# A change to a kernel

A Trainium2 kernel in raw Bass. Each change is traced through the code before it is run; then its result is given, and at the end why.

## The reference

~~~python
import numpy as np
import jax
import jax.numpy as jnp
def _softmax(x, axis=-1):
    return jax.nn.softmax(x, axis=axis)
def _gelu(x):
    return jax.nn.gelu(x, approximate=True)
def _silu(x):
    return jax.nn.silu(x)
def _sigmoid(x):
    return jax.nn.sigmoid(x)
def _layernorm(x, axis=-1, eps=1e-05):
    m = jnp.mean(x, axis=axis, keepdims=True)
    v = jnp.var(x, axis=axis, keepdims=True)
    return (x - m) / jnp.sqrt(v + eps)
def _scatter_add(tgt, idx, src, axis=0):
    return tgt.at[idx].add(src)
def _segment_sum(src, seg, n):
    return jax.ops.segment_sum(src, seg, n)
kernel_name = 'mk_cond_resid_d1_seqx_r4_102d6b'
def setup_inputs(seed: int=0):
    np.random.seed(seed)
    _w = jnp.asarray
    def _rec_inputs():
        import jax
        import jax.numpy as jnp
        _rk = jax.random.key(seed)
        x = -7.109e-05 + 0.9999 * jax.random.normal(jax.random.fold_in(_rk, 1), (64, 64, 512), jnp.float32)
        _lenS = 64 - jax.random.randint(jax.random.fold_in(_rk, 7), (64,), 0, max(1, 64 // 4) + 1, jnp.int32)
        _lenS2 = 64 - jax.random.randint(jax.random.fold_in(_rk, 8), (64,), 0, max(1, 64 // 4) + 1, jnp.int32)
        itok_B_1_198 = jax.random.randint(jax.random.fold_in(_rk, 11), (64,), 1, 199, jnp.int32)
        return (x, itok_B_1_198)
    x, itok_B_1_198 = _rec_inputs()
    def _L0_cond_setup():
        import jax, jax.numpy as jnp
        import numpy as np
        B, C, T = (128, 64, 512)
        S, D = (200, 64)
        key = jax.random.key(seed)
        k1, k2, k3 = jax.random.split(key, 3)
        x = jax.random.normal(k1, (B, C, T), dtype=jnp.float32)
        conditions = jax.random.randint(k2, (B,), 0, S, dtype=jnp.int64)
        weights = jax.random.normal(k3, (S, C, D), dtype=jnp.float32) / jnp.sqrt(jnp.float32(C))
        return {'x': x, 'conditions': conditions, 'weights': weights}
    _L0_cond_all = _L0_cond_setup()
    _L0_cond_in = {k: v for k, v in _L0_cond_all.items() if k in ('weights',)}
    del _L0_cond_all
    return {'x': x, 'itok_B_1_198': itok_B_1_198, 'L0_cond_weights': _L0_cond_in['weights']}
def reference(x, itok_B_1_198, L0_cond_weights):
    import jax
    import jax.numpy as jnp
    def _L0_cond_ref(x, conditions, weights):
        import jax, jax.numpy as jnp
        import numpy as np
        B, C, T = (128, 64, 512)
        S, D = (200, 64)
        w = weights[conditions]
        return jnp.einsum('bct,bcd->bdt', x, w)
    x = x + _L0_cond_ref(x, itok_B_1_198, L0_cond_weights)
    return x
_drawn_inputs = setup_inputs
def setup_inputs(seed=0):
    import zlib
    import numpy as np
    out = dict(_drawn_inputs(seed))
    spreads = {}
    factors = {}
    for name, (base, spread) in spreads.items():
        noise = np.random.default_rng([zlib.crc32(name.encode()), seed]).standard_normal(out[name].shape)
        drawn = base * np.exp(spread * noise) if base else spread * noise
        out[name] = jnp.asarray(drawn.astype(out[name].dtype))
    for name, factor in factors.items():
        out[name] = (out[name] * factor).astype(out[name].dtype)
    return out
~~~

## The kernel

This version passes the check below.

~~~python
import concourse.bass as bass
from concourse import mybir
from contextlib import ExitStack
PAIR = 2
def conditioned_residual_kernel(nc: bass.Bass, x: bass.AP, conditions: bass.AP, table: bass.AP, out: bass.AP):
    fp32 = mybir.dt.float32
    i32 = mybir.dt.int32
    ALU = mybir.AluOpType
    P, PAIRS, T = x.shape
    C = D = P // PAIR
    Q = 32
    K = C // Q
    TURNS = PAIRS // 4
    SETS = 2
    LAST = TURNS - 1
    TILED = TURNS // 2
    ctx = ExitStack()
    with ctx:
        def sbuf(name, shape, dtype):
            return ctx.enter_context(nc.sbuf_tensor(name, shape, dtype))
        def semaphore(name):
            return ctx.enter_context(nc.semaphore(name))
        x_sb = sbuf("x_sb", [P, PAIRS, T], fp32)
        y_sb = sbuf("y_sb", [P, PAIRS, T], fp32)
        condition = sbuf("condition", [1, PAIR, Q], i32)
        row_along = sbuf("row_along", [1, PAIR, K, Q], fp32)
        one = sbuf("one", [1, 1], fp32)
        piece = sbuf("piece", [P, K], fp32)
        table_row = sbuf("table_row", [P, 1], i32)
        gathered = sbuf("gathered", [P, D * Q], fp32)
        w_all = sbuf("w_all", [P, D, PAIRS], fp32)
        w_diag = sbuf("w_diag", [P, PAIRS - 4 * TILED, PAIR * D], fp32)
        product = [[ctx.enter_context(nc.psum_tensor(f"product{s}_{h}", [P, 2, T], fp32)) for h in range(PAIR)]
                   for s in range(SETS)]
        x_loaded = [semaphore(f"x_loaded{turn}") for turn in range(TURNS)]
        condition_loaded = semaphore("condition_loaded")
        one_set = semaphore("one_set")
        rows_along = semaphore("rows_along")
        rows_spread = semaphore("rows_spread")
        pieces_set = semaphore("pieces_set")
        rows_known = semaphore("rows_known")
        w_gathered = semaphore("w_gathered")
        identity_added = semaphore("identity_added")
        w_ready = semaphore("w_ready")
        w_zeroed = semaphore("w_zeroed")
        w_placed = semaphore("w_placed")
        multiplied = semaphore("multiplied")
        moved_by_act = semaphore("moved_by_act")
        moved_by_dve = semaphore("moved_by_dve")
        stored = semaphore("stored")
        block = ctx.enter_context(nc.Block())
        def halves(h):
            return slice(h * C, (h + 1) * C)
        def pairs_of(turn):
            return slice(4 * turn, 4 * turn + 4)
        def round_of(turn, j):
            return slice(4 * turn + 2 * j, 4 * turn + 2 * j + 2)
        @block.sync
        def _(sp):
            for turn in range(TURNS):
                sp.dma_start(x_sb[:, pairs_of(turn), :], x[:, pairs_of(turn), :]).then_inc(x_loaded[turn], 16)
            for turn in range(LAST):
                sp.wait_ge(moved_by_act, turn + 1)
                sp.wait_ge(moved_by_dve, turn + 1)
                sp.dma_start(out[:, pairs_of(turn), :], y_sb[:, pairs_of(turn), :]).then_inc(stored, 16)
            for j in range(2):
                sp.wait_ge(moved_by_act, TURNS + j)
                sp.wait_ge(moved_by_dve, TURNS + j)
                sp.dma_start(out[:, round_of(LAST, j), :], y_sb[:, round_of(LAST, j), :]).then_inc(stored, 16)
            sp.wait_ge(stored, 16 * (TURNS + 1))
        @block.scalar
        def _(act):
            act.dma_start(condition[:, :, :], conditions).then_inc(condition_loaded, 16)
            for turn in range(TURNS):
                if turn < TILED:
                    later = slice(4 * turn, 4 * turn + 4)
                    act.wait_ge(w_ready, 1)
                    for h in range(PAIR):
                        nc.scalar.copy(w_diag[halves(h), later, h * D:(h + 1) * D],
                                       w_all[halves(h), :, pairs_of(TILED + turn)].rearrange("p d n -> p n d")
                                       ).then_inc(w_placed, 1)
                if turn < LAST:
                    act.wait_ge(multiplied, turn + 1)
                    nc.scalar.copy(y_sb[:, 4 * turn:4 * turn + 2, :], product[turn % SETS][0][:, :, :]
                                   ).then_inc(moved_by_act, 1)
            for j in range(2):
                act.wait_ge(multiplied, TURNS + j)
                nc.scalar.copy(y_sb[:, 4 * LAST + 2 * j, :], product[LAST % SETS][j][:, 0, :]).then_inc(moved_by_act, 1)
        @block.gpsimd
        def _(pool):
            for q in range(P // Q):
                nc.gpsimd.memset(piece[q * Q:(q + 1) * Q, 0:1], float(1 - q % K)).then_inc(pieces_set, 1)
            pool.wait_ge(pieces_set, 2 * (P // Q))
            nc.gpsimd.memset(w_diag[halves(1), :, 0:D], 0.0).then_inc(w_zeroed, 1)
            pool.wait_ge(rows_known, 1)
            nc.gpsimd.indirect_dma_start(gathered[:, :], None, table,
                                         bass.IndirectOffsetOnAxis(ap=table_row[:, 0:1], axis=0)
                                         ).then_inc(w_gathered, 16)
        @block.tensor
        def _(pe):
            pe.wait_ge(one_set, 1)
            pe.wait_ge(rows_along, K)
            nc.tensor.matmul(product[0][0][:, 0, 0:1], row_along[:, :, :, :].rearrange("one h k n -> one (h k n)"),
                             one[:, :], start=True, stop=True).then_inc(rows_spread, 1)
            pe.wait_ge(w_ready, 1)
            for turn in range(TURNS):
                pe.wait_ge(x_loaded[turn], 16)
                if turn >= SETS:
                    pe.wait_ge(moved_by_act, turn - SETS + 1)
                    pe.wait_ge(moved_by_dve, turn - SETS + 1)
                if turn == TILED:
                    pe.wait_ge(w_zeroed, 2)
                if turn >= TILED:
                    pe.wait_ge(w_placed, PAIR * (turn - TILED + 1))
                for j in range(2):
                    for g in range(2):
                        n = 4 * turn + 2 * j + g
                        if turn >= TILED:
                            product_of = nc.tensor.matmul(product[turn % SETS][j][:, g, :], w_diag[:, n - 4 * TILED, :],
                                                          x_sb[:, n, :], start=True, stop=True)
                            continue
                        for h in range(PAIR):
                            product_of = nc.tensor.matmul(product[turn % SETS][h][halves(g), j, :],
                                                          w_all[halves(h), :, n], x_sb[halves(h), n, :],
                                                          start=True, stop=True)
                    if turn == LAST or j == 1:
                        product_of.then_inc(multiplied, 1)
        @block.vector
        def _(dve):
            nc.vector.memset(w_diag[halves(0), :, D:PAIR * D], 0.0).then_inc(w_zeroed, 1)
            nc.vector.memset(one[:, :], 1.0).then_inc(one_set, 1)
            for q in range(P // Q):
                nc.vector.memset(piece[q * Q:(q + 1) * Q, 1:2], float(q % K)).then_inc(pieces_set, 1)
            dve.wait_ge(condition_loaded, 16)
            for k in range(K):
                nc.vector.tensor_scalar(row_along[:, :, k, :], condition[:, :, :], float(K), float(k), ALU.mult, ALU.add
                                        ).then_inc(rows_along, 1)
            dve.wait_ge(rows_spread, 1)
            nc.vector.tensor_copy(table_row[:, :], product[0][0][:, 0, 0:1]).then_inc(rows_known, 1)
            dve.wait_ge(w_gathered, 16)
            diagonal = bass.AP(gathered, 0, [[D * Q, P], [Q + 1, Q], [Q * Q, K]])
            nc.vector.tensor_tensor(diagonal, diagonal, piece[:, :].unsqueeze(1).to_broadcast([P, Q, K]), ALU.add
                                    ).then_inc(identity_added, 1)
            dve.wait_ge(identity_added, 1)
            nc.vector.transpose(w_all[:, :, :], gathered[:, :].rearrange("p (d c) -> p d c", d=D)
                                ).then_inc(w_ready, 1)
            for turn in range(LAST):
                dve.wait_ge(multiplied, turn + 1)
                nc.vector.tensor_copy(y_sb[:, 4 * turn + 2:4 * turn + 4, :], product[turn % SETS][1][:, :, :]
                                      ).then_inc(moved_by_dve, 1)
            for j in range(2):
                dve.wait_ge(multiplied, TURNS + j)
                nc.vector.tensor_copy(y_sb[:, 4 * LAST + 2 * j + 1, :], product[LAST % SETS][j][:, 1, :]
                                      ).then_inc(moved_by_dve, 1)
def kernel(x, itok_B_1_198, L0_cond_weights):
    import numpy as np
    import concourse.bacc as bacc
    from concourse.bass_utils import run_bass_kernel_spmd
    nc = bacc.Bacc("TRN2", target_bir_lowering=False, num_devices=1)
    B, C, T = x.shape
    S, _, D = L0_cond_weights.shape
    Q = 32
    x_laid = np.asarray(x).reshape(B // PAIR, PAIR, C, T).transpose(1, 2, 0, 3).reshape(PAIR * C, B // PAIR, T)
    table = np.asarray(L0_cond_weights).reshape(S, C // Q, Q, D).transpose(0, 1, 3, 2).reshape(S * (C // Q), D * Q)
    arrays = {"x": np.ascontiguousarray(x_laid),
              "conditions": np.ascontiguousarray(np.asarray(itok_B_1_198).reshape(1, B // PAIR, PAIR).transpose(0, 2, 1)),
              "weights": np.ascontiguousarray(table)}
    args = [nc.dram_tensor(name, a.shape, mybir.dt.from_np(a.dtype), kind="ExternalInput").ap()
            for name, a in arrays.items()]
    out = nc.dram_tensor("out", x_laid.shape, mybir.dt.float32, kind="ExternalOutput").ap()
    conditioned_residual_kernel(nc, *args, out)
    result = run_bass_kernel_spmd(nc, [arrays], core_ids=[0])
    laid = np.asarray(result.results[0]["out"])
    tiled = laid[:, :B // 4].reshape(2, D, B // 16, PAIR, 2, T).transpose(2, 4, 0, 3, 1, 5).reshape(B // 2, D, T)
    whole = laid[:, B // 4:].reshape(PAIR, D, B // 4, T).transpose(2, 0, 1, 3).reshape(B // 2, D, T)
    return np.concatenate([tiled, whole])
~~~

## The check

Each version is built for the chip and then run in the instruction-level simulator with its race detector on. The run must end, and the outputs must be finite and agree with the reference within bounds. A version can fail by a data race, a semaphore race, a deadlock, NaN or inf, wrong values, a read of memory that it has not written, or a refusal by the build. The simulator fills memory that was never written with NaN and refuses most reads of bytes that still belong to an earlier tile.

## Change 1, to the kernel above

~~~diff
--- before.py
+++ after.py
@@ -25,6 +25,7 @@
         condition = sbuf("condition", [1, PAIR, Q], i32)
         row_along = sbuf("row_along", [1, PAIR, K, Q], fp32)
         one = sbuf("one", [1, 1], fp32)
+        zero = sbuf("zero", [P, 1], fp32)
         piece = sbuf("piece", [P, K], fp32)
         table_row = sbuf("table_row", [P, 1], i32)
         gathered = sbuf("gathered", [P, D * Q], fp32)
@@ -35,6 +36,7 @@
         x_loaded = [semaphore(f"x_loaded{turn}") for turn in range(TURNS)]
         condition_loaded = semaphore("condition_loaded")
         one_set = semaphore("one_set")
+        zero_set = semaphore("zero_set")
         rows_along = semaphore("rows_along")
         rows_spread = semaphore("rows_spread")
         pieces_set = semaphore("pieces_set")
@@ -43,7 +45,8 @@
         identity_added = semaphore("identity_added")
         w_ready = semaphore("w_ready")
         w_zeroed = semaphore("w_zeroed")
-        w_placed = semaphore("w_placed")
+        w_placed_by_act = semaphore("w_placed_by_act")
+        w_placed_by_dve = semaphore("w_placed_by_dve")
         multiplied = semaphore("multiplied")
         moved_by_act = semaphore("moved_by_act")
         moved_by_dve = semaphore("moved_by_dve")
@@ -57,7 +60,9 @@
             return slice(4 * turn + 2 * j, 4 * turn + 2 * j + 2)
         @block.sync
         def _(sp):
-            for turn in range(TURNS):
+            for part in (slice(0, P // 8), slice(P // 8, P)):
+                sp.dma_start(x_sb[part, pairs_of(0), :], x[part, pairs_of(0), :]).then_inc(x_loaded[0], 16)
+            for turn in range(1, TURNS):
                 sp.dma_start(x_sb[:, pairs_of(turn), :], x[:, pairs_of(turn), :]).then_inc(x_loaded[turn], 16)
             for turn in range(LAST):
                 sp.wait_ge(moved_by_act, turn + 1)
@@ -71,14 +76,17 @@
         @block.scalar
         def _(act):
             act.dma_start(condition[:, :, :], conditions).then_inc(condition_loaded, 16)
+            act.wait_ge(zero_set, 1)
+            for h in range(PAIR):
+                nc.scalar.copy(w_diag[halves(h), :, (1 - h) * D:(2 - h) * D],
+                               zero[halves(h), :].unsqueeze(2).to_broadcast([C, PAIRS - 4 * TILED, D])
+                               ).then_inc(w_zeroed, 1)
+            act.wait_ge(w_ready, 1)
             for turn in range(TURNS):
                 if turn < TILED:
-                    later = slice(4 * turn, 4 * turn + 4)
-                    act.wait_ge(w_ready, 1)
-                    for h in range(PAIR):
-                        nc.scalar.copy(w_diag[halves(h), later, h * D:(h + 1) * D],
-                                       w_all[halves(h), :, pairs_of(TILED + turn)].rearrange("p d n -> p n d")
-                                       ).then_inc(w_placed, 1)
+                    nc.scalar.copy(w_diag[halves(0), pairs_of(turn), 0:D],
+                                   w_all[halves(0), :, pairs_of(TILED + turn)].rearrange("p d n -> p n d")
+                                   ).then_inc(w_placed_by_act, 1)
                 if turn < LAST:
                     act.wait_ge(multiplied, turn + 1)
                     nc.scalar.copy(y_sb[:, 4 * turn:4 * turn + 2, :], product[turn % SETS][0][:, :, :]
@@ -90,8 +98,6 @@
         def _(pool):
             for q in range(P // Q):
                 nc.gpsimd.memset(piece[q * Q:(q + 1) * Q, 0:1], float(1 - q % K)).then_inc(pieces_set, 1)
-            pool.wait_ge(pieces_set, 2 * (P // Q))
-            nc.gpsimd.memset(w_diag[halves(1), :, 0:D], 0.0).then_inc(w_zeroed, 1)
             pool.wait_ge(rows_known, 1)
             nc.gpsimd.indirect_dma_start(gathered[:, :], None, table,
                                          bass.IndirectOffsetOnAxis(ap=table_row[:, 0:1], axis=0)
@@ -104,14 +110,15 @@
                              one[:, :], start=True, stop=True).then_inc(rows_spread, 1)
             pe.wait_ge(w_ready, 1)
             for turn in range(TURNS):
-                pe.wait_ge(x_loaded[turn], 16)
+                pe.wait_ge(x_loaded[turn], 32 if turn == 0 else 16)
                 if turn >= SETS:
                     pe.wait_ge(moved_by_act, turn - SETS + 1)
                     pe.wait_ge(moved_by_dve, turn - SETS + 1)
                 if turn == TILED:
                     pe.wait_ge(w_zeroed, 2)
                 if turn >= TILED:
-                    pe.wait_ge(w_placed, PAIR * (turn - TILED + 1))
+                    pe.wait_ge(w_placed_by_act, turn - TILED + 1)
+                    pe.wait_ge(w_placed_by_dve, turn - TILED + 1)
                 for j in range(2):
                     for g in range(2):
                         n = 4 * turn + 2 * j + g
@@ -127,7 +134,7 @@
                         product_of.then_inc(multiplied, 1)
         @block.vector
         def _(dve):
-            nc.vector.memset(w_diag[halves(0), :, D:PAIR * D], 0.0).then_inc(w_zeroed, 1)
+            nc.vector.memset(zero[:, :], 0.0).then_inc(zero_set, 1)
             nc.vector.memset(one[:, :], 1.0).then_inc(one_set, 1)
             for q in range(P // Q):
                 nc.vector.memset(piece[q * Q:(q + 1) * Q, 1:2], float(q % K)).then_inc(pieces_set, 1)
@@ -137,6 +144,7 @@
                                         ).then_inc(rows_along, 1)
             dve.wait_ge(rows_spread, 1)
             nc.vector.tensor_copy(table_row[:, :], product[0][0][:, 0, 0:1]).then_inc(rows_known, 1)
+            dve.wait_ge(pieces_set, 2 * (P // Q))
             dve.wait_ge(w_gathered, 16)
             diagonal = bass.AP(gathered, 0, [[D * Q, P], [Q + 1, Q], [Q * Q, K]])
             nc.vector.tensor_tensor(diagonal, diagonal, piece[:, :].unsqueeze(1).to_broadcast([P, Q, K]), ALU.add
@@ -144,7 +152,12 @@
             dve.wait_ge(identity_added, 1)
             nc.vector.transpose(w_all[:, :, :], gathered[:, :].rearrange("p (d c) -> p d c", d=D)
                                 ).then_inc(w_ready, 1)
+            dve.wait_ge(w_ready, 1)
             for turn in range(LAST):
+                if turn < TILED:
+                    nc.vector.tensor_copy(w_diag[halves(1), pairs_of(turn), D:PAIR * D],
+                                          w_all[halves(1), :, pairs_of(TILED + turn)].rearrange("p d n -> p n d")
+                                          ).then_inc(w_placed_by_dve, 1)
                 dve.wait_ge(multiplied, turn + 1)
                 nc.vector.tensor_copy(y_sb[:, 4 * turn + 2:4 * turn + 4, :], product[turn % SETS][1][:, :, :]
                                       ).then_inc(moved_by_dve, 1)
~~~

### Trace

1. The hunks, in order.
   - New SBUF tile `zero` [128,1] fp32.
   - New semaphore `zero_set`.
   - `w_placed` splits into `w_placed_by_act` and `w_placed_by_dve`.
   - The turn-0 load of `x_sb` becomes two DMAs, partitions 0:16 and 16:128, both on `x_loaded[0]`.
   - ScalarE waits on `zero_set`, zeroes the two off-diagonal blocks of `w_diag` by broadcasting `zero`, waits once on `w_ready`, and places only the upper-left blocks.
   - GpSimd loses its `pieces_set` wait and its `w_diag` memset.
   - TensorE waits for 32 on `x_loaded[0]`, and for both placement semaphores.
   - VectorE sets `zero` instead of a `w_diag` block, waits on `pieces_set` and on `w_ready`, and places the lower-right blocks.

2. Sizes. x is [64,64,512], so the laid-out x is [128,32,512]: PAIRS=32, C=D=64, Q=32, K=2, TURNS=8, LAST=7, TILED=4. `w_diag` is [128,16,128]. `zero` adds 4 bytes per partition before padding, and PSUM is not touched: four tensors of 4 KiB fill the same eight banks.

3. Is the broadcast operand well formed, and are its bytes written? `zero[halves(h), :]` is [64,1]. `.unsqueeze(2)` makes it [64,1,1], and broadcasting gives [64,16,64]. The destination `w_diag[halves(h), :, (1 - h) * D:(2 - h) * D]` is [64,16,64] too. Only free dims repeat; dim 0 still steps one row. VectorE writes all 128 partitions in `nc.vector.memset(zero[:, :], 0.0).then_inc(zero_set, 1)`, and ScalarE has `act.wait_ge(zero_set, 1)` ahead of both copies. That memset stands first on VectorE, before any wait, so the ScalarE wait cannot stall. Reading and writing SBUF is legal for ScalarE.

4. Does every byte of `w_diag` get a writer? For h=0 the zero goes to partitions 0:64, columns 64:128. For h=1 it goes to partitions 64:128, columns 0:64. ScalarE's placement fills partitions 0:64, columns 0:64; VectorE's fills partitions 64:128, columns 64:128 (`D:PAIR * D`). On turns 0, 1, 2 and 3 `pairs_of(turn)` is 0:4, 4:8, 8:12 and 12:16, so all 16 pairs are covered. The sources are `pairs_of(4 + turn)`, that is 16:20, 20:24, 24:28 and 28:32 of `w_all`. TensorE at n=16 reads index 0, at n=23 index 7, at n=31 index 15. These match pair for pair. The four regions are disjoint, so the ScalarE zero copy and the VectorE placement need no order between them.

5. Are the placements ordered before their readers? At turn 4 TensorE requires `w_zeroed` 2, both increments from ScalarE, then `w_placed_by_act` 1 and `w_placed_by_dve` 1. At turn 5 it requires 2 of each, at turn 7 it requires 4. Each semaphore has one incrementing engine and one increment per turn 0..3, so value t+1 means the block of turn t has completed. All other readers of the zero blocks come later on TensorE.

6. Does VectorE read its own `w_all` too early? The transpose increments `w_ready` once, and the added `dve.wait_ge(w_ready, 1)` stands before the first placement. The Trainium skill, in its VectorE page, says the drain between operations does not make a same-engine read-after-write safe, so this wait matters, and it is present. ScalarE waits on `w_ready` before its loop, TensorE before turn 0.

7. Does removing GpSimd's wait expose `piece`? GpSimd's four memsets write column 0 and VectorE's four write column 1. Previously the eight increments were waited for on GpSimd, ahead of the gather VectorE depends on. Now VectorE runs `dve.wait_ge(pieces_set, 2 * (P // Q))`, that is 8, before the `tensor_tensor`. Eight is the total, so it needs all eight whatever their order. GpSimd's memsets precede its first wait and VectorE's precede `condition_loaded`, so the value is always reached. The gather still waits on `rows_known`.

8. Can the split load pass early? The Trainium skill's DMA page warns that two DMAs in flight on one semaphore can fill a partial count. Here the wait is 32 and the two DMAs contribute 16 each, so 32 is the full total and cannot be reached with either incomplete. The parts cover 0:16 and 16:128 without overlap, and the source slices match. Turns 1..7 keep their own semaphores and 16. Each `x_loaded` has exactly one wait.

9. Can the new order deadlock? ScalarE reaches `w_ready` after `zero_set`; neither depends on TensorE's main loop. VectorE's chain is condition, rows, TensorE spread, table row, GpSimd gather, diagonal, transpose. TensorE's spread needs only `one_set` and `rows_along`. ScalarE issued the condition DMA before its new wait. In the loop, turn 0: VectorE places, then waits `multiplied` 1; TensorE gives it after `x_loaded[0]`. At turn 2 TensorE needs `moved_by_act` 1 and `moved_by_dve` 1, each given after `multiplied` 1. At turn 4 it needs moves 3 and placements 1, the latter issued long before. At turn 7 it needs placements 4, issued before each engine's `multiplied` 4 wait. No cycle.

10. PSUM neighbours. `table_row` is read from `product[0][0]` before `w_ready`, and turn 0 writes there after it. Evacuation on turns 0..6 keeps ScalarE on tensor 0 and VectorE on tensor 1. On the last turn they split g=0 and g=1, different banks. The placements touch only SBUF.

11. VectorE's new copy has one input, starting at partition 64, as does its output; both are fp32 and [64,4,64]. The gathered and `piece` operands still start at partition 0 together, so no two-input quadrant mismatch arises.

12. No fault emerges. The riskiest new access is VectorE's read of `w_all` right behind its own transpose, closed by `dve.wait_ge(w_ready, 1)`; next is the diagonal add, closed by the `pieces_set` wait of 8. The residual doubt is the builder's treatment of the broadcast source. The forecast is a pass.

Verdict before the run: it passes the check (chance of passing: 92 in 100).

### Result

The version passed the check. It also gave the right result on a Trainium2 chip.

## Why change 1 passed

A near version failed with a data race:

~~~text
RaceCondition: Single-core race (core 0)
READ(piece) without proper synchronization with prior op WRITE(piece) which is Pool instruction #5, but this READ is only synchronized with Pool instructions through #4.
Prior Instruction I-120 :  PL Memset out=[dt.float32@piece_set:[[2, 32], [1, 1]]] mode=Const constant=1065353216  update:S[pieces_set]++1
Current Instruction I-225 : DVE TensorTensor wait:S[w_gathered]>=16 out=[dt.float32@gathered_set:[[2048, 128], [33, 32], [1024, 2]]] in=[dt.float32@gathered_set:[[2048, 128], [33, 32], [1024, 2]], dt.float32@piece_set:[[2, 128], [0, 32], [1, 2]]] op=AluOpType.add  update:S[identity_added]++1
~~~

From that version to this one:

~~~diff
--- before.py
+++ after.py
@@ -145,4 +145,5 @@
             dve.wait_ge(rows_spread, 1)
             nc.vector.tensor_copy(table_row[:, :], product[0][0][:, 0, 0:1]).then_inc(rows_known, 1)
+            dve.wait_ge(pieces_set, 2 * (P // Q))
             dve.wait_ge(w_gathered, 16)
             diagonal = bass.AP(gathered, 0, [[D * Q, P], [Q + 1, Q], [Q * Q, K]])
~~~

The weak place is the diagonal add, `nc.vector.tensor_tensor(diagonal, diagonal, piece[:, :].unsqueeze(1)...`, whose `piece` has two writers: GpSimd sets column 0 and VectorE sets column 1. The change deletes GpSimd's `pool.wait_ge(pieces_set, 2 * (P // Q))`, which had stood ahead of the gather and so reached VectorE through `w_gathered`.

Its replacement is `dve.wait_ge(pieces_set, 2 * (P // Q))` on the reader itself. P is 128 and Q is 32, so it waits for 8, the sum of four GpSimd and four VectorE increments. No smaller set of memsets reaches 8.

The near version lacks exactly that line. Its message names the pair: a Pool Memset of `piece` that increments `pieces_set`, and a DVE TensorTensor that waits only on `S[w_gathered]>=16` and is ordered with Pool only through #4, one short of #5. The constant 1065353216 is 1.0, so the memset is the one for q = 0 or q = 2; no offset is printed to choose.

The deciding rule comes from the message: the gather's completion does not order the earlier Pool memset. The GPSIMD page agrees in kind: an instruction's completion gates what waits on its own semaphore, and does not hold back the next Pool instruction.

The trace in hindsight. The forecast was right. Step 7 decided it: it saw that the deleted GpSimd wait had covered `piece`, and closed the gap with the VectorE wait for 8, the total of 4 + 4. The near version's race is the one that step asked about. Step 12 ranked that wait second, behind the `w_ready` wait on the transposed `w_all`; removing the latter was not run.

The result settles the doubt of step 12 about the broadcast source of `zero`: the build took it. It also bears out the full count of 32 for the split load in step 8 and the absence of a cycle in step 9.

To carry over. When a wait is removed from an engine that only passed an order on to a later reader through a DMA, check that the reader is still ordered after every writer, as here by waiting itself for the full count of the writers' increments.
